# A change to a kernel

A Trainium2 kernel in raw Bass. Each change is traced through the code before it is run; then its result is given, and at the end why.

## The inputs

From the reference program:

~~~python
kernel_name = 'mk_sandwich_d1_jaxref_r8_0aab4e'
~~~

The reference program's inputs, by name, type and shape:

~~~text
L0_attn_input_states: float32 [4, 512, 512]
L0_attn_in_proj_w: float32 [18560, 512]
L0_attn_conv_w: float32 [10240, 1, 4]
L0_attn_conv_b: float32 [10240]
L0_attn_dt_bias: float32 [128]
L0_attn_A_log: float32 [128]
L0_attn_D: float32 [128]
L0_attn_norm_w: float32 [8192]
L0_attn_out_w: float32 [512, 8192]
L0_ffn_gate_w: float32 [8, 512]
L0_ffn_base_w: float32 [512, 512]
L0_ffn_base_b: float32 [512]
L0_ffn_lora_A: float32 [8, 16, 512]
L0_ffn_lora_B: float32 [8, 512, 16]
~~~

## The kernel

This version passes the check below. Parts that the changes do not touch are left out, as marked.

~~~python
from contextlib import ExitStack
import concourse.bass as bass
from concourse import mybir
F32 = mybir.dt.float32
F32R = mybir.dt.float32r
BF16 = mybir.dt.bfloat16
U32 = mybir.dt.uint32
ALU = mybir.AluOpType
ACT = mybir.ActivationFunctionType
P = 128
BATCH, SEQ, HID = 4, 512, 512
TOKENS = BATCH * SEQ
TILES = TOKENS // P
HEADS, HD, NS, GROUPS = 128, 64, 128, 8
HG = HEADS // GROUPS
HH = HG // 2
GW = HG * HD
HW = HH * HD
INTER = HEADS * HD
TAPS = 4
KT = HID // P
UT = 256
CU = UT // P
UNITS = TOKENS // UT
XC = GW // P
CT = XC + 2
GI = CU * 2
ITEMS = CT + GI
ORDER = [("tile", 0), ("tile", 1), ("tile", 2), ("tile", 3), ("tile", 4), ("gate", 0), ("tile", 5), ("tile", 6),
         ("gate", 1), ("tile", 7), ("tile", 8), ("tile", 9), ("gate", 2), ("gate", 3)]
AT_TILE = [ORDER.index(("tile", j)) for j in range(CT)]
AT_GATE = [ORDER.index(("gate", k)) for k in range(GI)]
NPRE = 4
STEPS = CU * 2
PAR = CT * (TAPS + 1) + XC
NARR = 5
WG = 2 * KT
PIECES = ([("c", j) for j in range(7)] + [("g", p) for p in range(WG)] + [("c", j) for j in range(7, CT)]
          + [("o", j) for j in range(XC)])
EPS = 1e-5
E, TOPK, RANK = 8, 2, 16
ER = E * RANK
SCALING = 32.0 / 16.0
DT, WDL, EC, CUM, DD = range(NARR)
def phase_inputs(nc, a, dr):
    with ExitStack() as ctx:
        def sb(name, shape, dt=F32):
            return ctx.enter_context(nc.sbuf_tensor(name, shape, dt))
        def pb(name):
            return ctx.enter_context(nc.psum_tensor(name, [P, 512], F32))
        def sem(name):
            return ctx.enter_context(nc.semaphore(name))
# ... lines 53 to 68 left out
        W = GROUPS * TILES * HG
# ... lines 70 to 110 left out
        NB = W // 512
        with nc.Block() as block:
            @block.sync
            def _(sp):
                sp.dma_start(wdt[:, :, :], a["wdt"]).then_inc(par_in, 16)
                for src, dst in ((a["dt_bias"], bias_b), (a["a_log"], alog_b), (a["d"], d_b)):
                    sp.dma_start(dst[:, :], src.partition_broadcast(P)).then_inc(par_in, 16)
                def load(t, i):
                    sp.dma_start(xin[:, i, :], x_v[bass.ds(t * P, P), :]).then_inc(x_in[i], 16)
                def store(n, i):
                    sp.wait_ge(lo_done, 2 * n + i + 1)
                    sp.dma_start(dr["xt"][bass.ds(n, 1), :, :, :, i * P:(i + 1) * P]
                                 .rearrange("o p l k t -> (o p) (l k) t"),
                                 xhl[:, i, :, :, :].rearrange("p l k t -> p (l k) t").bitcast(F32)).then_inc(xt_out[i], 16)
                load(0, 0)
                load(1, 1)
                with sp.Fori(0, TILES // 2 - 1) as n:
                    for i in range(2):
                        sp.wait_ge(normed, 2 * n + i + 1)
                        load(2 * n + 2 + i, i)
                        store(n, i)
                for i in range(2):
                    store(TILES // 2 - 1, i)
                sp.wait_ge(zeroed, 1)
                for t in range(TILES):
                    sp.dma_start(dr["acc"][t, :, :], zero[:, :]).then_inc(zero_out, 16)
                sp.wait_ge(v, 11 + 3)
                for g in range(GROUPS):
                    sp.dma_start(dr["tok"][g].rearrange("u p c a h -> p u (c a h)"),
                                 tok[:, g * TILES:(g + 1) * TILES, :, :]
                                 .rearrange("p (u c) a h -> p u (c a h)", c=CU)).then_inc(last_out, 16)
                sp.wait_ge(cum_t, NB + NB)
                for n in range(W // P):
                    sp.dma_start(dr["cum"][n * P:(n + 1) * P, :], cumT[:, n * P:(n + 1) * P]).then_inc(last_out, 16)
                sp.wait_ge(last_out, 16 * (GROUPS + W // P))
                sp.wait_ge(zero_out, 16 * TILES)
                sp.wait_ge(xt_out[0], 16 * (TILES // 2))
                sp.wait_ge(xt_out[1], 16 * (TILES // 2))
            @block.gpsimd
            def _(pool):
                pool.memset(zero[:, :], 0.0).then_inc(zeroed, 1)
                pool.memset(ident[:, :], 0.0).then_inc(consts, 1)
                pool.memset(incl[:, :], 1.0).then_inc(consts, 1)
                pool.memset(rest[:, :], 1.0).then_inc(consts, 1)
                pool.wait_ge(consts, 4)
                pool.affine_select(out=ident[:, :], in_=ident[:, :], compare_op=ALU.not_equal, fill=1.0,
                                   base=0, pattern=[[-1, P]], channel_multiplier=1).then_inc(consts, 1)
                pool.affine_select(out=incl[:, :], in_=incl[:, :], compare_op=ALU.is_ge, fill=0.0,
                                   base=0, pattern=[[1, P]], channel_multiplier=-1).then_inc(consts, 1)
                pool.affine_select(out=rest[:, :], in_=rest[:, :], compare_op=ALU.is_gt, fill=0.0,
                                   base=0, pattern=[[-1, P]], channel_multiplier=1).then_inc(consts, 1)
                with pool.Fori(0, TILES // 2) as n:
                    for i in range(2):
                        pool.wait_ge(stat, 4 * n + 2 * i + 2)
                        pool.tensor_tensor(rstd[:, i, :], mv[:, i, 1:2], eps_t[:, :], ALU.add).then_inc(var_eps, 1)
                        pool.wait_ge(var_eps, 2 * n + i + 1)
                        pool.tensor_tensor(rstd[:, i, :], rstd[:, i, :], mhalf[:, :], ALU.pow).then_inc(rstd_done, 1)
# ... lines 168 to 244 left out
            def _(act):
                with act.Fori(0, TILES // 2) as n:
                    for i in range(2):
                        act.wait_ge(turned, 2 * n + i + 1)
                        act.wait_ge(xt_out[i], 16 * n)
                        act.activation(xhl[:, i, 0, :, :].rearrange("p k t -> p (k t)"), pT[i][:, :],
                                       ACT.Copy).then_inc(hi_done, 1)
                act.wait_ge(v, 1)
                act.activation(e[:, :], e[:, :], ACT.Exp, scale=-1.0).then_inc(s, 1)
                act.wait_ge(v, 2)
                act.activation(ln[:, :], u[:, :], ACT.Ln).then_inc(s, 1)
                act.activation(a_b[:, :], alog_b[:, :], ACT.Exp).then_inc(s, 1)
                act.wait_ge(cum_t, NB)
                act.activation(tok[:, :, EC, :], cum[:, :].rearrange("p (n h) -> p n h", h=HG),
                               ACT.Exp).then_inc(s, 1)
                for n in range(NB):
                    act.wait_ge(cum_mm, NB)
                    last = act.activation(u[:, n * 512:(n + 1) * 512], pRn[n], ACT.Exp)
                last.then_inc(s, 1)
            @block.tensor
            def _(pe):
                pe.wait_ge(consts, 7)
                pe.wait_ge(par_in, 64)
                with pe.Fori(0, TILES // 2) as n:
                    for i in range(2):
                        pe.wait_ge(normed, 2 * n + i + 1)
                        for k in range(KT):
                            mm = pe.transpose(pT[i][:, k * P:(k + 1) * P], xn[:, i, k * P:(k + 1) * P], ident[:, :])
                        mm.then_inc(turned, 1)
                        pe.wait_ge(copied, 2 * n + i + 1)
                        for k in range(KT):
                            mm = pe.matmul(pD[i][:, 0:HEADS], xnT[:, i, k, :], wdt[:, k, :],
                                           start=(k == 0), stop=(k == KT - 1))
                        mm.then_inc(dt_mm, 1)
                pe.wait_ge(v, 12)
                pe.wait_ge(dt_raw, TILES)
                for n in range(NB):
                    part = slice(n * 512, (n + 1) * 512)
                    if n >= 2:
                        pe.wait_ge(cum_t, n - 1)
                    pe.matmul(pRn[n], rest[:, :], dA[:, part], start=True, stop=True)
                    pe.matmul(pC[n % 2][:, :], incl[:, :], dA[:, part], start=True, stop=True).then_inc(cum_mm, 1)
                pe.wait_ge(cum_t, NB)
                for n in range(NB):
                    if n >= 2:
                        pe.wait_ge(cum_t, NB + n - 1)
                    for j in range(512 // P):
                        c = n * 512 + j * P
                        mm = pe.transpose(pC[n % 2][:, j * P:(j + 1) * P], cum[:, c:c + P], ident[:, :])
                    mm.then_inc(cum_mm, 1)
def phase_mixer(nc, a, dr):
    with ExitStack() as ctx:
        def sb(name, shape, dt=F32):
            return ctx.enter_context(nc.sbuf_tensor(name, shape, dt))
        def pb(name):
            return ctx.enter_context(nc.psum_tensor(name, [P, 512], F32))
        def sem(name):
            return ctx.enter_context(nc.semaphore(name))
# ... lines 303 to 319 left out
        S = sb("S", [P, STEPS, HH, P])
# ... lines 321 to 323 left out
        xdt = sb("xdt", [P, HW])
# ... lines 325 to 339 left out
        pX, pI, pY, pS, pG, pO = (pb(n) for n in ("pX", "pI", "pY", "pS", "pG", "pO"))
# ... lines 341 to 353 left out
        def step_n(q, s, k):
            return 2 * STEPS * q + STEPS * s + k + 1
        def item_n(q, s, i):
            return 2 * ITEMS * q + ITEMS * s + i + 1
        def conv_n(q, s, j):
            return 2 * CT * q + CT * s + j + 1
        def pre_of(s, j):
            return (CT * s + j) % NPRE
        def chunk_n(q, s, c):
            return 2 * CU * q + CU * s + c + 1
        def unit_n(q, s):
            return 2 * q + s + 1
        def earlier(unit, k=0):
            return k > 0 or unit[1] == 1 or not isinstance(unit[0], int) or unit[0] > 0
        def has_inter(s, k):
            return not (s == 0 and k < 2)
        def has_state(s, k):
            return not (s == 1 and k >= 2)
        def inter_n(q, s, k):
            return 6 * q + STEPS * s + k - 1
        def state_n(q, s, k):
            return 6 * q + STEPS * s + k + 1
        def decay_n(q, s, k):
            return 4 * q + STEPS * s + k - 1
        def head_bc(t):
            return t.unsqueeze(2).broadcast_to([P, HH, HD])
        def by_head(t):
            return t.rearrange("p (h d) -> p h d", h=HH)
        def tok_of(s, k, arr):
            h = (k % 2) * HH
            return tok[:, s, k // 2, arr, h:h + HH]
        def slots(eng, body):
            body(None, (0, 0), 0, 0, False)
            with eng.Fori(0, GROUPS - 1) as g:
                with eng.Fori(0, BATCH - 1) as v:
                    q = g * BATCH + v
                    body((q, 0), (q, 1), g, v, False)
                    body((q, 1), (q + 1, 0), g, v, False)
                q = g * BATCH + BATCH - 1
                body((q, 0), (q, 1), g, BATCH - 1, True)
                body((q, 1), (q + 1, 0), g, BATCH - 1, True)
            g = GROUPS - 1
            with eng.Fori(0, BATCH - 1) as v:
                q = v + g * BATCH
                body((q, 0), (q, 1), g, v, False)
                body((q, 1), (q + 1, 0), g, v, False)
            q = GROUPS * BATCH - 1
            body((q, 0), (q, 1), g, BATCH - 1, False)
            body((q, 1), None, g, BATCH - 1, False)
        def raw_of(kind, j):
            return raw[:, PIECES.index((kind, j)) % 2, :]
        def raw_n(g, kind, j):
            return 16 * (len(PIECES) // 2 * g + PIECES.index((kind, j)) // 2 + 1)
        def wc_part(l, j):
            return Wc[:, l, j, :, :].rearrange("p k c -> p (k c)")
        def wg_part(l, p):
            half, k = divmod(p, KT)
            return Wg[:, l, k, half * HW:(half + 1) * HW]
        def norm_of(j):
            return par[:, CT * (TAPS + 1) + j:CT * (TAPS + 1) + j + 1]
        with nc.Block() as block:
            @block.sync
            def _(sp):
                split_of = {"c": (wc_lo, CT), "g": (wg_lo, WG), "o": (wo_lo, XC)}
                source = {"c": a["wc"], "g": a["wg"], "o": a["wo"]}
                def load_w(g, *which):
                    for n in which:
                        kind, j = PIECES[n]
                        many = split_of[kind][1]
                        if n >= 2 or not isinstance(g, int):
                            old_kind, old = PIECES[n - 2]
                            old_split, old_many = split_of[old_kind]
                            sp.wait_ge(old_split, old_many * (g if n >= 2 else g - 1) + old + 1)
                        sp.dma_start(raw[:, n % 2, :], source[kind][bass.ds(g * many + j, 1), :, :]
                                     .rearrange("o p n -> (o p) n")).then_inc(w_in[n % 2], 16)
                def load_xt(b, s):
                    sp.dma_start(xT[:, s, :, :, :].rearrange("p l k t -> p (l k t)").bitcast(F32),
                                 dr["xt"][bass.ds(2 * b + s, 1)].rearrange("o p l k t -> (o p) (l k t)")
                                 ).then_inc(xt_in[s], 16)
                def load_tok(g, b, s):
                    sp.dma_start(tok[:, s, :, :, :].rearrange("p c a h -> p (c a h)"),
                                 dr["tok_f"][bass.ds(g * UNITS + 2 * b + s, 1)]
                                 .rearrange("o p n -> (o p) n")).then_inc(tok_in[s], 16)
                def load_cum(g, b, s, k):
                    row = g * TILES * HG + (b * 4 + 2 * s + k // 2) * HG + (k % 2) * HH
                    sp.dma_start(S[:, k, :, :].rearrange("p h i -> p (h i)"),
                                 dr["cum"][bass.ds(row, HH), :].rearrange("h i -> (h i)")
                                 .partition_broadcast(P)).then_inc(cum_in[k], 16)
                def load_acc(w, v, c):
                    q, s = w
                    if earlier(w):
                        sp.wait_ge(acc_out[c], 32 * q + 16 * s)
                    sp.dma_start(acc[:, c, :], dr["acc"][bass.ds(4 * v + 2 * s + c, 1)]
                                 .rearrange("o p n -> (o p) n")).then_inc(acc_in[c], 16)
                def store_acc(w, v, c):
                    q, s = w
                    sp.wait_ge(acc_ok, chunk_n(q, s, c))
                    sp.dma_start(dr["acc"][bass.ds(4 * v + 2 * s + c, 1)].rearrange("o p n -> (o p) n"),
                                 acc[:, c, :]).then_inc(acc_out[c], 16)
                def body(w, u, g, v, reload):
                    if w is None:
                        sp.dma_start(params[:, :, :], a["params"]).then_inc(par_in, 16)
                        load_xt(0, 0)
                        load_tok(0, 0, 0)
                        load_w(0, 0, 1, 2)
                        load_xt(0, 1)
                        load_w(0, *range(3, len(PIECES)))
                        for k in range(STEPS):
                            load_cum(0, 0, 0, k)
                        return
                    q, s = w
                    has_next = not isinstance(v, int) or v < BATCH - 1
                    final = not has_next and not reload
                    if reload and s == 0:
                        load_w(g + 1, 0, 1)
                    ug, ub = (g, v) if s == 0 else (g, v + 1) if has_next else (g + 1, 0)
                    if u is not None and not final:
                        sp.wait_ge(item, item_n(u[0], u[1], -1))
                        load_xt(v + 1 if has_next else 0, s)
                    if u is not None:
                        if earlier(w):
                            sp.wait_ge(g_ok, step_n(q, s, -1))
                        load_tok(ug, ub, 1 - s)
                    for c in range(CU):
                        load_acc(w, v, c)
                    for k in range(STEPS):
                        if u is not None:
                            sp.wait_ge(intra, step_n(q, s, k))
                            load_cum(ug, ub, 1 - s, k)
                        if k == 3:
                            store_acc(w, v, 0)
                        if reload:
                            load_w(g + 1, *([(), (2, 3), (4, 5), (6, 7, 8)] if s == 0 else
                                            [(9, 10, 11, 12), (13, 14), (15, 16), (17, 18, 19)])[k])
                    if reload and s == 1:
                        load_w(g + 1, *range(20, len(PIECES)))
                    store_acc(w, v, 1)
                slots(sp, body)
                for c in range(CU):
                    sp.wait_ge(acc_out[c], 16 * GROUPS * TILES // 2)
            @block.tensor
            def _(pe):
                def project(u, i, g, fresh):
                    q, s = u
                    if i == 0:
                        pe.wait_ge(xt_in[s], 16 * q + 16)
                    kind, j = ORDER[i]
                    if fresh:
                        if kind == "tile":
                            pe.wait_ge(wc_lo, CT * g + j + 1)
                        else:
                            pe.wait_ge(wg_lo, WG * g + KT * (1 + j % 2))
                    if earlier(u, i // 2):
                        pe.wait_ge(taken, item_n(q, s, i - 2))
                    A = pA[i % 2]
                    n = 0
                    for k in range(KT):
                        for wl, xl in ((0, 0), (0, 1), (1, 0)):
                            if kind == "tile":
                                mm = pe.matmul(A[:, 0:UT], Wc[:, wl, j, k, :], xT[:, s, xl, k, :],
                                               start=(n == 0), stop=(n == 3 * KT - 1))
                            else:
                                half, c = j % 2, j // 2
                                mm = pe.matmul(A[:, :], xT[:, s, xl, k, c * P:(c + 1) * P],
                                               Wg[:, wl, k, half * HW:(half + 1) * HW],
                                               start=(n == 0), stop=(n == 3 * KT - 1))
                            n += 1
                    mm.then_inc(item, 1)
                def turn_x(w, k):
                    q, s = w
                    if k == 0:
                        pe.wait_ge(silued, conv_n(q, s, 5))
                    if k == 1:
                        pe.wait_ge(silued, conv_n(q, s, CT - 1))
                    if earlier(w, k):
                        pe.wait_ge(x_copied, step_n(q, s, k - 1))
                    for j in range(4):
                        mm = pe.transpose(pX[:, j * P:(j + 1) * P],
                                          hsT[:, s, (k % 2) * 4 + j, (k // 2) * P:(k // 2 + 1) * P], ident[:, :])
                    mm.then_inc(turned, 1)
                def score(w):
                    q, s = w
                    pe.wait_ge(silued, conv_n(q, s, 1))
                    if earlier(w):
                        pe.wait_ge(state_ok, state_n(q, s, -1) if s == 1 else 6 * q)
                    for c in range(CU):
                        part = slice(c * P, (c + 1) * P)
                        pe.matmul(pS[:, c * P:(c + 1) * P], bcT[:, s, 0, part], bcT[:, s, 1, part],
                                  start=True, stop=True)
                    for c in range(CU):
                        part = slice(c * P, (c + 1) * P)
                        mm = pe.transpose(pS[:, (CU + c) * P:(CU + c + 1) * P], bcT[:, s, 0, part], ident[:, :])
                    mm.then_inc(bg, 1)
                def scan(w, k):
                    q, s = w
                    pe.wait_ge(xdt_ok, step_n(q, s, k))
                    pe.wait_ge(s_ok, step_n(q, s, k))
                    if earlier(w, k):
                        pe.wait_ge(y_ok, step_n(q, s, k - 1))
                    for h in range(HH):
                        mm = pe.matmul(pY[:, h * HD:(h + 1) * HD], S[:, k, h, :], xdt[:, h * HD:(h + 1) * HD],
                                       start=True, stop=True)
                    mm.then_inc(intra, 1)
                    if has_inter(s, k):
                        pe.wait_ge(state_ok, state_n(q, s, k - 2))
                        half = (k % 2) * HW
                        pe.matmul(pI[:, :], bcT[:, s, 1, (k // 2) * P:(k // 2 + 1) * P],
                                  state[:, half:half + HW], start=True, stop=True).then_inc(inter, 1)
                    if has_state(s, k):
                        pe.wait_ge(xw_ok, state_n(q, s, k))
                        if k == 0:
                            pe.wait_ge(bgc, unit_n(q, s))
                        else:
                            pe.wait_ge(state_ok, state_n(q, s, k - 1))
                        pe.matmul(pS[:, :], Bt[:, k // 2, :], xw[:, :], start=True, stop=True).then_inc(states, 1)
                def turn_g(w, k):
                    q, s = w
                    pe.wait_ge(g_ok, step_n(q, s, k))
                    if earlier(w, k):
                        pe.wait_ge(g_lo, step_n(q, s, k - 1))
                    for j in range(4):
                        mm = pe.transpose(pG[:, j * P:(j + 1) * P], gg[:, j * P:(j + 1) * P], ident[:, :])
                    mm.then_inc(g_turned, 1)
                def output(w, g, k):
                    q, s = w
                    if s == 0 and k < 2:
                        pe.wait_ge(wo_lo, XC * g + 4 * k + 4)
                    if k % 2 == 0 and earlier(w, k):
                        pe.wait_ge(acc_ok, chunk_n(q, s, k // 2 - 1))
                    pe.wait_ge(g_lo, step_n(q, s, k))
                    n = 0
                    for j in range(4):
                        for gl, wl in ((0, 0), (0, 1), (1, 0)):
                            mm = pe.matmul(pO[:, :], gT[:, gl, j, :], Wo[:, wl, (k % 2) * 4 + j, :],
                                           start=(k % 2 == 0 and n == 0), stop=(k % 2 == 1 and n == 11))
                            n += 1
                    mm.then_inc(o_mm, 1)
                def body(w, u, g, v, reload):
                    fresh = u is not None and u[1] == 0 and (w is None or reload)
                    ug = g if w is None else g + 1
                    def items(*which):
                        if u is not None:
                            for i in which:
                                project(u, i, ug, fresh)
                    if w is None:
                        items(*range(ITEMS))
                        score(u)
                        turn_x(u, 0)
                        return
                    scan(w, 0)
                    turn_x(w, 1)
                    items(0, 1, 2, 3)
                    scan(w, 1)
                    turn_x(w, 2)
                    turn_g(w, 0)
                    items(4, 5)
                    output(w, g, 0)
                    scan(w, 2)
                    turn_x(w, 3)
                    turn_g(w, 1)
                    items(6, 7, 8)
                    output(w, g, 1)
                    scan(w, 3)
                    turn_g(w, 2)
                    items(9, 10)
                    output(w, g, 2)
                    items(11)
                    turn_g(w, 3)
                    if u is not None:
                        score(u)
                        turn_x(u, 0)
                    items(12)
                    output(w, g, 3)
                    items(13)
                pe.wait_ge(consts, 4)
                slots(pe, body)
            @block.scalar
            def _(act):
                def hi_c(g, j, used):
                    n = PIECES.index(("c", j)) % 2
                    act.wait_ge(w_in[n], raw_n(g, "c", j))
                    if used is not None:
                        act.wait_ge(item, used)
                    act.activation(wc_part(0, j), raw_of("c", j), ACT.Copy).then_inc(wc_hi, 1)
                def hi_g(g, p, used):
                    act.wait_ge(w_in[PIECES.index(("g", p)) % 2], raw_n(g, "g", p))
                    if used is not None:
                        act.wait_ge(item, used)
                    act.activation(wg_part(0, p), raw_of("g", p), ACT.Copy).then_inc(wg_hi, 1)
                def hi_o(g, j, used):
                    if j == 0:
                        act.wait_ge(par_ok, g + 1)
                    act.wait_ge(w_in[PIECES.index(("o", j)) % 2], raw_n(g, "o", j))
                    if used is not None:
                        act.wait_ge(o_mm, used)
                    act.activation(Wo[:, 0, j, :], raw_of("o", j), ACT.Copy, scale=norm_of(j)).then_inc(wo_hi, 1)
                def take(u, i):
                    q, s = u
                    kind, j = ORDER[i]
                    act.wait_ge(item, item_n(q, s, i))
                    if kind == "gate":
                        half, c = j % 2, j // 2
                        if earlier(u):
                            act.wait_ge(g_ok, step_n(q, s, 2 * c + half) - STEPS)
                        act.activation(sgate[:, c, half * HW:(half + 1) * HW], pA[i % 2][:, :],
                                       ACT.Silu).then_inc(taken, 1)
                        return
                    n = 2 * CT * q + CT * s + j
                    if earlier(u, j // NPRE):
                        act.wait_ge(conved, n + 1 - NPRE)
                    act.activation(pre[:, pre_of(s, j), TAPS - 1:], pA[i % 2][:, 0:UT], ACT.Copy).then_inc(taken, 1)
                def silu(u, j):
                    q, s = u
                    act.wait_ge(conved, conv_n(q, s, j))
                    out = bcT[:, s, j, :] if j < 2 else hsT[:, s, j - 2, :]
                    act.activation(out, conv[:, j % 2, :], ACT.Silu).then_inc(silued, 1)
                def copy_x(w, k):
                    q, s = w
                    act.wait_ge(turned, step_n(q, s, k))
                    if earlier(w, k):
                        act.wait_ge(xD_ok, step_n(q, s, k - 1))
                    act.activation(xtok[:, :], pX[:, :], ACT.Copy).then_inc(x_copied, 1)
                def relu(w, k):
# ... lines 677 to 679 left out
                    act.wait_ge(cum_in[k], 32 * q + 16 * s + 16)
                    if has_inter(s, k) and has_state(s, k):
                        act.activation(cdec[:, k, :], S[:, k, :, P - 1], ACT.Copy).then_inc(cum_last, 1)
                        act.wait_ge(cum_last, decay_n(q, s, k))
# ... lines 684 to 688 left out
                def decay(w, k):
                    q, s = w
                    act.wait_ge(relued, step_n(q, s, k))
                    if has_inter(s, k) and has_state(s, k):
                        act.activation(cdec[:, k, :], cdec[:, k, :], ACT.Exp).then_inc(cdec_ok, 1)
                    act.activation(S[:, k, :, :], S[:, k, :, :], ACT.Exp, scale=-1.0).then_inc(exped, 1)
                def square(w, k):
                    q, s = w
                    act.wait_ge(g_ok, step_n(q, s, k))
                    act.activation(sq[:, :], gg[:, :], ACT.Square, scale=GW ** -0.5,
                                   accum_out=ss[:, k:k + 1]).then_inc(squared, 1)
                def hi(w, k):
                    q, s = w
                    act.wait_ge(g_turned, step_n(q, s, k))
                    if earlier(w, k):
                        act.wait_ge(o_mm, step_n(q, s, k - 1))
                    act.activation(gT[:, 0, :, :].rearrange("p j t -> p (j t)"), pG[:, :],
                                   ACT.Copy).then_inc(g_hi, 1)
                def body(w, u, g, v, reload):
                    def proj(*which):
                        if u is not None:
                            for i in which:
                                take(u, i)
                    def act_on(*which):
                        if u is not None:
                            for j in which:
                                silu(u, j)
                    def new_c(slot, *which):
                        if reload and w[1] == slot:
                            for j in which:
                                hi_c(g + 1, j, item_n(w[0], 1, AT_TILE[j]))
                    def new_g(*which):
                        if reload and w[1] == 1:
                            for p in which:
                                hi_g(g + 1, p, item_n(w[0], 1, AT_GATE[2 + p // KT]))
                    def new_o(*which):
                        if reload and w[1] == 1:
                            for j in which:
                                hi_o(g + 1, j, step_n(w[0], 1, 2 + j // 4))
# ... lines 728 to 805 left out
            def _(dve):
                def lo_c(g, j):
                    dve.wait_ge(wc_hi, CT * g + j + 1)
                    dve.tensor_sub(wc_part(1, j), raw_of("c", j), wc_part(0, j).bitcast(F32)).then_inc(wc_lo, 1)
                def lo_o(g, j):
                    dve.wait_ge(wo_hi, XC * g + j + 1)
                    dve.scalar_tensor_tensor(out=Wo[:, 1, j, :], in0=raw_of("o", j), scalar=norm_of(j),
                                             in1=Wo[:, 0, j, :].bitcast(F32), op0=ALU.mult,
                                             op1=ALU.subtract).then_inc(wo_lo, 1)
                def convolve(u, j):
# ... lines 816 to 822 left out
                    dve.tensor_copy(pre[:, r, 0:TAPS - 1],
                                    zero3[:, :] if s == 0 else tails[:, j, :]).then_inc(pre_ok, 1)
                    dve.tensor_scalar(conv[:, b, :], pre[:, r, TAPS - 1:], tp(TAPS - 1), tp(TAPS),
                                      ALU.mult, ALU.add).then_inc(tap, 1)
# ... lines 827 to 837 left out
                def mask_scores(w):
                    q, s = w
                    dve.wait_ge(bg, unit_n(q, s))
                    dve.tensor_tensor(Gm[:, :, :], pS[:, 0:CU * P].rearrange("p (c i) -> p c i", c=CU),
                                      mask[:, :].unsqueeze(1).broadcast_to([P, CU, P]), ALU.mult)
                    dve.tensor_copy(Bt[:, :, :].rearrange("p c n -> p (c n)"),
                                    pS[:, CU * P:2 * CU * P]).then_inc(bgc, 1)
                def scores(w, k):
                    q, s = w
                    if k == 0:
                        dve.wait_ge(bgc, unit_n(q, s))
                    dve.wait_ge(exped, step_n(q, s, k))
                    dve.tensor_tensor(S[:, k, :, :], S[:, k, :, :],
                                      Gm[:, k // 2, :].unsqueeze(1).broadcast_to([P, HH, P]),
                                      ALU.mult).then_inc(s_ok, 1)
                def sums(w, k):
                    q, s = w
                    if earlier(w, k):
                        dve.wait_ge(g_ok, step_n(q, s, k - 1))
                    dve.wait_ge(xD_ok, step_n(q, s, k))
                    dve.wait_ge(intra, step_n(q, s, k))
                    ins = dve.tensor_tensor(ya[:, :], pY[:, :], xD[:, :], ALU.add)
                    if has_inter(s, k):
                        dve.wait_ge(inter, inter_n(q, s, k))
                        ins = dve.tensor_tensor(by_head(yb[:, :]), by_head(pI[:, :]),
                                                head_bc(tok_of(s, k, EC)), ALU.mult)
                    ins.then_inc(y_ok, 1)
                def update(w, k):
                    q, s = w
                    if not has_state(s, k):
                        return
                    half = slice((k % 2) * HW, (k % 2) * HW + HW)
                    dve.wait_ge(states, state_n(q, s, k))
                    if has_inter(s, k):
                        dve.wait_ge(decayed, decay_n(q, s, k))
                        dve.tensor_tensor(state[:, half], pS[:, :], state[:, half], ALU.add).then_inc(state_ok, 1)
                    else:
                        dve.tensor_copy(state[:, half], pS[:, :]).then_inc(state_ok, 1)
                def lo(w, k):
                    q, s = w
                    dve.wait_ge(g_hi, step_n(q, s, k))
                    dve.tensor_sub(gT[:, 1, :, :].rearrange("p j t -> p (j t)"), pG[:, :],
                                   gT[:, 0, :, :].rearrange("p j t -> p (j t)").bitcast(F32)).then_inc(g_lo, 1)
                def accumulate(w, c):
                    q, s = w
                    dve.wait_ge(o_mm, step_n(q, s, 2 * c + 1))
                    dve.wait_ge(r_ok, chunk_n(q, s, c))
                    dve.wait_ge(acc_in[c], 32 * q + 16 * s + 16)
                    dve.scalar_tensor_tensor(out=acc[:, c, :], in0=pO[:, :], scalar=rv[:, c:c + 1],
                                             in1=acc[:, c, :], op0=ALU.mult, op1=ALU.add).then_inc(acc_ok, 1)
                def body(w, u, g, v, reload):
                    def conv(*which):
                        if u is not None:
                            for j in which:
                                convolve(u, j)
                    def new_c(slot, *which):
                        if reload and w[1] == slot:
                            for j in which:
                                lo_c(g + 1, j)
                    def new_o(*which):
                        if reload and w[1] == 1:
                            for j in which:
                                lo_o(g + 1, j)
                    if w is None:
                        for j in range(5):
                            lo_c(0, j)
                            convolve(u, j)
                        for j in range(5, CT):
                            lo_c(0, j)
                        for j in range(XC):
                            lo_o(0, j)
                        for j in range(5, CT):
                            convolve(u, j)
                        mask_scores(u)
                        for k in range(STEPS):
                            scores(u, k)
                        return
                    if reload and w[1] == 1:
                        dve.tensor_copy(par[:, :], params[:, bass.ds(g + 1, 1), :]
                                        .rearrange("p o n -> p (o n)")).then_inc(par_ok, 1)
                        dve.wait_ge(par_ok, g + 2)
                    sums(w, 0)
                    conv(0)
                    update(w, 0)
                    conv(1, 2)
                    sums(w, 1)
                    lo(w, 0)
                    update(w, 1)
                    conv(3)
                    new_c(0, 0, 1)
                    conv(4)
                    sums(w, 2)
                    lo(w, 1)
                    update(w, 2)
                    conv(5)
                    new_c(0, 2, 3)
                    conv(6)
                    new_c(1, 7)
                    accumulate(w, 0)
                    sums(w, 3)
                    lo(w, 2)
                    update(w, 3)
                    new_c(1, 8, 9)
                    conv(7)
                    new_c(0, 4)
                    conv(8, 9)
                    lo(w, 3)
                    if u is not None:
                        mask_scores(u)
                    new_c(0, 5, 6)
                    if u is not None:
                        for k in range(STEPS):
                            scores(u, k)
                    new_o(0, 1, 2, 3)
                    accumulate(w, 1)
                    new_o(4, 5, 6, 7)
                dve.memset(zero3[:, :], 0.0)
                dve.memset(eps_t[:, :], EPS)
                dve.memset(mhalf[:, :], -0.5).then_inc(consts, 1)
                dve.wait_ge(par_in, 16)
                dve.tensor_copy(par[:, :], params[:, 0, :]).then_inc(par_ok, 1)
                dve.wait_ge(par_ok, 1)
                dve.wait_ge(consts, 4)
                slots(dve, body)
            @block.gpsimd
            def _(pool):
                def times(w, dst, k, arr):
                    return pool.tensor_tensor(by_head(dst[:, :]), by_head(xtok[:, :]),
                                              head_bc(tok_of(w[1], k, arr)), ALU.mult)
                def scale_x(w, k):
                    q, s = w
                    pool.wait_ge(x_copied, step_n(q, s, k))
                    if k == 0:
                        pool.wait_ge(tok_in[s], 16 * q + 16)
                    if earlier(w, k):
                        pool.wait_ge(intra, step_n(q, s, k - 1))
                    times(w, xdt, k, DT).then_inc(xdt_ok, 1)
                    if has_state(s, k):
                        if k > 0 or s == 1:
                            pool.wait_ge(states, state_n(q, s, k - 1))
                        elif earlier(w):
                            pool.wait_ge(states, 6 * q)
                        times(w, xw, k, WDL).then_inc(xw_ok, 1)
                    if earlier(w, k):
                        pool.wait_ge(y_ok, step_n(q, s, k - 1))
                    times(w, xD, k, DD).then_inc(xD_ok, 1)
                def gate(w, k):
                    q, s = w
                    pool.wait_ge(y_ok, step_n(q, s, k))
                    if has_inter(s, k):
                        pool.tensor_tensor(ya[:, :], ya[:, :], yb[:, :], ALU.add).then_inc(y_sum, 1)
                        pool.wait_ge(y_sum, inter_n(q, s, k))
                    if earlier(w, k):
                        pool.wait_ge(g_turned, step_n(q, s, k - 1))
                        pool.wait_ge(squared, step_n(q, s, k - 1))
# ... lines 993 to 996 left out
                def decay_state(w, k):
                    q, s = w
                    if not (has_inter(s, k) and has_state(s, k)):
                        return
                    half = slice((k % 2) * HW, (k % 2) * HW + HW)
                    pool.wait_ge(inter, inter_n(q, s, k))
                    pool.wait_ge(cdec_ok, decay_n(q, s, k))
                    pool.tensor_tensor(by_head(state[:, half]), by_head(state[:, half]),
                                       head_bc(cdec[:, k, :]), ALU.mult).then_inc(decayed, 1)
                def norm(w, c):
                    q, s = w
                    n = chunk_n(q, s, c - 1)
                    pool.wait_ge(squared, step_n(q, s, 2 * c + 1))
                    if earlier(w, c):
                        pool.wait_ge(acc_ok, n)
                    pool.tensor_tensor(rv[:, c:c + 1], ss[:, 2 * c:2 * c + 1], ss[:, 2 * c + 1:2 * c + 2],
                                       ALU.add).then_inc(ss_sum, 1)
                    pool.wait_ge(ss_sum, 2 * n + 1)
                    pool.tensor_tensor(rv[:, c:c + 1], rv[:, c:c + 1], eps_t[:, :], ALU.add).then_inc(ss_sum, 1)
                    pool.wait_ge(ss_sum, 2 * n + 2)
                    pool.tensor_tensor(rv[:, c:c + 1], rv[:, c:c + 1], mhalf[:, :], ALU.pow).then_inc(r_ok, 1)
                def lo_g(g, p):
                    pool.wait_ge(wg_hi, WG * g + p + 1)
                    pool.tensor_tensor(wg_part(1, p), raw_of("g", p), wg_part(0, p).bitcast(F32),
                                       ALU.subtract).then_inc(wg_lo, 1)
                def body(w, u, g, v, reload):
                    if w is None:
                        for p in range(WG):
                            lo_g(0, p)
                        scale_x(u, 0)
                        return
                    def new_g(*which):
                        if reload and w[1] == 1:
                            for p in which:
                                lo_g(g + 1, p)
                    new_g(0, 1)
                    for k in range(STEPS):
                        if k < STEPS - 1:
                            scale_x(w, k + 1)
                        if k == 0:
                            new_g(2, 3)
                        decay_state(w, k)
                        if k == 1:
                            new_g(4, 5)
                        gate(w, k)
                        if k == 1:
                            new_g(6, 7)
                        if k == 2:
                            norm(w, 0)
                    if u is not None:
                        scale_x(u, 0)
                    norm(w, 1)
# ... lines 1049 to 1056 left out
def phase_experts(nc, a, dr, out):
    with ExitStack() as ctx:
        def sb(name, shape, dt=F32):
            return ctx.enter_context(nc.sbuf_tensor(name, shape, dt))
        def pb(name):
            return ctx.enter_context(nc.psum_tensor(name, [P, 512], F32))
        def sem(name):
            return ctx.enter_context(nc.semaphore(name))
        NR = E + ER
# ... lines 1066 to 1074 left out
        NB = 4
# ... lines 1076 to 1105 left out
        with nc.Block() as block:
            @block.sync
            def _(sp):
                sp.dma_start(base[:, :, :], a["base"]).then_inc(par_in, 16)
                sp.dma_start(rl[:, :, :], a["rl"]).then_inc(par_in, 16)
                sp.dma_start(lb[:, :], a["lb"]).then_inc(par_in, 16)
                sp.dma_start(bias[:, :], a["base_b"].partition_broadcast(P)).then_inc(par_in, 16)
                def load(n, p):
                    for i in range(2):
                        t, j = 4 * n + 2 * p + i, 2 * p + i
                        sp.dma_start(y[:, j, :], dr["acc"][bass.ds(t, 1)]
                                     .rearrange("o p n -> (o p) n")).then_inc(pair_in[p], 16)
                        sp.dma_start(x[:, j, :], a["x"][bass.ds(t * P, P), :]).then_inc(pair_in[p], 16)
                def store(n, p):
                    for i in range(2):
                        t = 4 * n + 2 * p + i
                        sp.wait_ge(done, t + 1)
                        sp.dma_start(out[bass.ds(t * P, P), :], fo[:, i, :]).then_inc(pair_out[i], 16)
                load(0, 0)
                load(0, 1)
                with sp.Fori(0, TILES // NB - 1) as n:
                    for p in range(2):
                        store(n, p)
                        load(n + 1, p)
                for p in range(2):
                    store(TILES // NB - 1, p)
                for i in range(2):
                    sp.wait_ge(pair_out[i], 16 * (TILES // 2))
            @block.gpsimd
            def _(pool):
                pool.memset(ident[:, :], 0.0).then_inc(consts, 1)
                pool.memset(eidx[:, :], 0.0).then_inc(consts, 1)
                pool.wait_ge(consts, 3)
                pool.affine_select(out=ident[:, :], in_=ident[:, :], compare_op=ALU.not_equal, fill=1.0,
                                   base=0, pattern=[[-1, P]], channel_multiplier=1).then_inc(consts, 1)
                pool.iota(eidx[:, :], pattern=[[1, E]], base=0, channel_multiplier=0,
                          allow_small_or_imprecise_dtypes=True).then_inc(consts, 1)
                with pool.Fori(0, TILES // NB) as n:
                    for c in range(2 * 3 * 2):
                        which, i = (c // 2) % 3, c % 2
                        pool.wait_ge(var_ok, 12 * n + c + 1)
                        pool.tensor_tensor(rs[:, i, which:which + 1], mv[:, i, which, 1:2], eps_t[:, :],
                                           ALU.add).then_inc(rsum, 1)
                        pool.wait_ge(rsum, 12 * n + c + 1)
                        pool.tensor_tensor(rs[:, i, which:which + 1], rs[:, i, which:which + 1], mhalf[:, :],
                                           ALU.pow).then_inc(rstd_ok, 1)
            @block.scalar
            def _(act):
                with act.Fori(0, TILES // NB) as n:
                    for p in range(2):
                        for i in range(2):
                            act.wait_ge(turned, 4 * n + 2 * p + i + 1)
                            act.activation(xnT[:, i, :, :].rearrange("p k t -> p (k t)"), pT[i][:, :],
                                           ACT.Copy).then_inc(xT_ok, 1)
                        for i in range(2):
                            act.wait_ge(gap_ok, 4 * n + 2 * p + i + 1)
                            act.activation(ex[:, i, :], gap[:, i, :], ACT.Exp).then_inc(ex_ok, 1)
                        for i in range(2):
                            act.wait_ge(low_turned, 4 * n + 2 * p + i + 1)
                            act.activation(lowT[:, i, :], pL[i][0:ER, 0:P], ACT.Copy).then_inc(lowT_ok, 1)
            @block.tensor
            def _(pe):
                pe.wait_ge(consts, 5)
                pe.wait_ge(par_in, 64)
                with pe.Fori(0, TILES // NB) as n:
                    for p in range(2):
                        t0 = 4 * n + 2 * p
                        for i in range(2):
                            pe.wait_ge(xn_ok, t0 + i + 1)
                            for k in range(KT):
                                mm = pe.transpose(pT[i][:, k * P:(k + 1) * P], xn[:, i, k * P:(k + 1) * P],
                                                  ident[:, :])
                            mm.then_inc(turned, 1)
                        for i in range(2):
                            pe.wait_ge(xT_ok, t0 + i + 1)
                            for k in range(KT):
                                mm = pe.matmul(pR[i][:, 0:NR], xnT[:, i, k, :], rl[:, k, :],
                                               start=(k == 0), stop=(k == KT - 1))
                            mm.then_inc(routed, 1)
                        for i in range(2):
                            for k in range(KT):
                                pe.matmul(pF[i][:, :], xnT[:, i, k, :], base[:, k, :], start=(k == 0), stop=False)
                        for i in range(2):
                            pe.wait_ge(low_ok, t0 + i + 1)
                            pe.transpose(pL[i][0:ER, 0:P], low[:, i, :], ident[:, :]).then_inc(low_turned, 1)
                        for i in range(2):
                            pe.wait_ge(lowT_ok, t0 + i + 1)
                            pe.matmul(pF[i][:, :], lowT[:, i, :], lb[:, :], start=False, stop=True).then_inc(ffn, 1)
            @block.vector
            def _(dve):
# ... lines 1196 to 1199 left out
                PER_BODY = NB * 17
                with dve.Fori(0, TILES // NB) as n:
                    at = [0]
                    def step(ins):
                        ins.then_inc(v, 1)
                        at[0] += 1
                        dve.wait_ge(v, PER_BODY * n + at[0])
                    def variance(i, which, src):
                        step(dve.bn_stats(stats[:, i, :], src))
                        dve.memset(junk[:, :], 0.0)
                        dve.bn_aggr(mv[:, i, which, :], stats[:, i, :]).then_inc(var_ok, 1)
                    for p in range(2):
                        t0 = 4 * n + 2 * p
# ... lines 1213 to 1262 left out
def program(nc, a, out):
    dr = {
        "xt": nc.dram_tensor("scratch_xt", [UNITS, P, 2, KT, UT], F32).ap(),
        "tok": nc.dram_tensor("scratch_tok", [GROUPS, UNITS, P, CU, NARR, HG], F32).ap(),
        "cum": nc.dram_tensor("scratch_cum", [GROUPS * TILES * HG, P], F32).ap(),
        "acc": nc.dram_tensor("scratch_acc", [TILES, P, HID], F32).ap(),
    }
    dr["tok_f"] = dr["tok"].rearrange("g u p c a h -> (g u) p (c a h)")
    phase_inputs(nc, a, dr)
    phase_mixer(nc, a, dr)
    phase_experts(nc, a, dr, out)
def kernel(**inputs):
# ... lines 1275 to 1284 left out
    def channels(t):
        n = t.shape[-1]
        x, b, cc = (t[lo:hi].reshape(GROUPS, -1, P, n) for lo, hi in (
            (0, INTER), (INTER, INTER + GROUPS * NS), (INTER + GROUPS * NS, INTER + 2 * GROUPS * NS)))
        return _np.concatenate([b, cc, x], axis=1)
# ... lines 1290 to 1310 left out
    aps = {n: nc.dram_tensor("in_" + n, t.shape, _mybir.dt.from_np(t.dtype), kind="ExternalInput").ap()
           for n, t in arrays.items()}
    out = nc.dram_tensor("out", [TOKENS, HID], _mybir.dt.float32, kind="ExternalOutput").ap()
# ... lines 1314 to 1317 left out
~~~

## The check

Each version is built for the chip and then run in the instruction-level simulator with its race detector on. The run must end, and the outputs must be finite and agree with the reference within bounds. A version can fail by a data race, a semaphore race, a deadlock, NaN or inf, wrong values, a read of memory that it has not written, or a refusal by the build. The simulator fills memory that was never written with NaN and refuses most reads of bytes that still belong to an earlier tile. The race detector takes semaphore waits and drains, with what follows from them, as order. Queue order serves between TensorE's matmuls and transposes, except in the row-tile case below; on another engine it does not order a compute instruction's write after an earlier compute instruction's read, whatever the distance. It also counts as data races, when nothing orders them, two engines on one PSUM bank and 32-partition quadrant, reads included; two matmuls from different row tiles of one tiling mode into one bank and quadrant; and two Pool instructions in which different Q7 cores both read or both write the same 16 partitions, the cores being counted from each operand's start partition. A wait on an engine's compute instruction covers its earlier compute instructions. Most reads of SBUF or PSUM bytes last written under another tensor's name are refused, padding included.

## Change 1, to the kernel above

~~~diff
--- before.py
+++ after.py
@@ -493,7 +493,7 @@
                     sp.wait_ge(acc_out[c], 16 * GROUPS * TILES // 2)
             @block.tensor
             def _(pe):
-                def project(u, i, g, fresh):
+                def project(u, i, g, fresh, also=None):
                     q, s = u
                     if i == 0:
                         pe.wait_ge(xt_in[s], 16 * q + 16)
@@ -518,6 +518,8 @@
                                                Wg[:, wl, k, half * HW:(half + 1) * HW],
                                                start=(n == 0), stop=(n == 3 * KT - 1))
                             n += 1
+                            if also is not None and n > 3 * KT - HH:
+                                intra_head(*also, n - 3 * KT + HH - 1)
                     mm.then_inc(item, 1)
                 def turn_x(w, k):
                     q, s = w
@@ -544,16 +546,19 @@
                         part = slice(c * P, (c + 1) * P)
                         mm = pe.transpose(pS[:, (CU + c) * P:(CU + c + 1) * P], bcT[:, s, 0, part], ident[:, :])
                     mm.then_inc(bg, 1)
+                def intra_head(w, k, h):
+                    q, s = w
+                    if h == 0:
+                        pe.wait_ge(xdt_ok, step_n(q, s, k))
+                        pe.wait_ge(s_ok, step_n(q, s, k))
+                        if earlier(w, k):
+                            pe.wait_ge(y_ok, step_n(q, s, k - 1))
+                    mm = pe.matmul(pY[:, h * HD:(h + 1) * HD], S[:, k, h, :], xdt[:, h * HD:(h + 1) * HD],
+                                   start=True, stop=True)
+                    if h == HH - 1:
+                        mm.then_inc(intra, 1)
                 def scan(w, k):
                     q, s = w
-                    pe.wait_ge(xdt_ok, step_n(q, s, k))
-                    pe.wait_ge(s_ok, step_n(q, s, k))
-                    if earlier(w, k):
-                        pe.wait_ge(y_ok, step_n(q, s, k - 1))
-                    for h in range(HH):
-                        mm = pe.matmul(pY[:, h * HD:(h + 1) * HD], S[:, k, h, :], xdt[:, h * HD:(h + 1) * HD],
-                                       start=True, stop=True)
-                    mm.then_inc(intra, 1)
                     if has_inter(s, k):
                         pe.wait_ge(state_ok, state_n(q, s, k - 2))
                         half = (k % 2) * HW
@@ -587,18 +592,22 @@
                             mm = pe.matmul(pO[:, :], gT[:, gl, j, :], Wo[:, wl, (k % 2) * 4 + j, :],
                                            start=(k % 2 == 0 and n == 0), stop=(k % 2 == 1 and n == 11))
                             n += 1
+                            if k < STEPS - 1 and n > 12 - HH:
+                                intra_head(w, k + 1, n - 12 + HH - 1)
                     mm.then_inc(o_mm, 1)
                 def body(w, u, g, v, reload):
                     fresh = u is not None and u[1] == 0 and (w is None or reload)
                     ug = g if w is None else g + 1
-                    def items(*which):
+                    def items(*which, also=None):
                         if u is not None:
                             for i in which:
-                                project(u, i, ug, fresh)
+                                project(u, i, ug, fresh, also)
                     if w is None:
                         items(*range(ITEMS))
                         score(u)
                         turn_x(u, 0)
+                        for h in range(HH):
+                            intra_head(u, 0, h)
                         return
                     scan(w, 0)
                     turn_x(w, 1)
@@ -624,7 +633,7 @@
                         turn_x(u, 0)
                     items(12)
                     output(w, g, 3)
-                    items(13)
+                    items(13, also=(u, 0))
                 pe.wait_ge(consts, 4)
                 slots(pe, body)
             @block.scalar
@@ -920,22 +929,22 @@
                     conv(0)
                     update(w, 0)
                     conv(1, 2)
+                    lo(w, 0)
                     sums(w, 1)
-                    lo(w, 0)
                     update(w, 1)
                     conv(3)
                     new_c(0, 0, 1)
                     conv(4)
+                    lo(w, 1)
                     sums(w, 2)
-                    lo(w, 1)
                     update(w, 2)
                     conv(5)
                     new_c(0, 2, 3)
                     conv(6)
                     new_c(1, 7)
                     accumulate(w, 0)
+                    lo(w, 2)
                     sums(w, 3)
-                    lo(w, 2)
                     update(w, 3)
                     new_c(1, 8, 9)
                     conv(7)
~~~

### Trace

1. Hunks in order.
 - `project` gains `also`; after `n += 1` it can issue `intra_head`, writing bank pY between the last pA matmuls.
 - New `intra_head(w, k, h)` holds the waits on `xdt_ok`, `s_ok`, `y_ok`, the pY matmul and the `intra` increment. `scan` loses all of these and keeps `inter` (pI) and `states` (pS).
 - `output(w, g, k)` for k = 0, 1, 2 issues the eight heads of step k+1 between its last eight pO matmuls.
 - `items` passes `also`; the prologue adds eight heads of step 0 after `turn_x(u, 0)`.
 - `items(13)` becomes `items(13, also=(u, 0))`.
 - DVE: `lo(w, 0)`, `lo(w, 1)`, `lo(w, 2)` each move ahead of `sums(w, 1)`, `sums(w, 2)`, `sums(w, 3)`. They read pG and gT hi, write gT lo and increment `g_lo`.

2. Head indices. In `project`, 3*KT = 12 and HH = 8, so `n > 4` gives n = 5..12 and h = n - 12 + 8 - 1 = 0..7. In `output`, `n > 12 - HH` gives the same 0..7. Each step gets eight heads and one increment at h = 7. The helper's `mm` is local, so `mm.then_inc(item, 1)` and `mm.then_inc(o_mm, 1)` still attach to the last pA or pO matmul. For `u = None`, `items` does nothing, so `(None, 0)` is never unpacked. Counts close.

3. Does the interleaving spoil an accumulation? The head writes pY with `start=True, stop=True`, while the open group is in pA or pO, other banks. The Trainium skill's PSUM page says `first_mm` clears only the bank holding the output, on the quadrants written. pA and pO keep their bits. The eight heads use disjoint 64-column ranges of pY, and each is a single complete matmul, so clearing pY's bits between heads loses nothing.

4. `scan` lost `y_ok`, which also protected pI: is the pI write now free to hit the bank while DVE reads it in `sums(w, k-1)`? The heads of step k come earlier on PE than `scan(w, k)`: output(w, k-1) for k = 1..3, item 13 or the prologue for k = 0. Head 0 waits `y_ok, step_n(q, s, k - 1)`, whose increment is on the final read in `sums`. The pI write stays behind that wait.

5. pY itself: head 0 of k+1 needs `y_ok` of k, incremented after DVE's pY read. xdt: Pool's `scale_x(w, k)` waits `intra, step_n(q, s, k - 1)` before rewriting xdt, and the head waits `xdt_ok`. S: sp waits `intra` before `load_cum`. The same semaphores still surround the moved matmuls.

6. First cycle question, the ordinary body. output(w, 0) waits `g_lo` of step 0 and contains intra of step 1. `sums(w, 1)` needs that intra. With `lo(w, 0)` ahead of it, DVE posts `g_lo` before blocking. `lo(w, 0)` needs `g_hi`, which comes after `turn_g(w, 0)`, after Pool's `gate(w, 0)`, after `y_ok` of step 0. Pool's preceding `scale_x(w, 1)` needs `x_copied` of step 1, intra 0, states 0 and y_ok 0, all available. The printed edges for k = 0 close; the ACT body order is left out, so nothing is concluded about its placement of `relu` and `hi`.

7. Steps 1 and 2 similarly. PE: scan(w,2), turn_x(w,3), turn_g(w,1), items(6,7,8), output(w,1) with intra 2. DVE: lo(w,1), then sums(w,2), then conv(5), conv(6), accumulate(w,0), lo(w,2), sums(w,3). `accumulate(w, 0)` needs `o_mm` of step 1, posted by output(w,1), and `r_ok`, which needs Pool's scale_x(w,3) and gate(w,2); both need only intra 2 and y_ok 2 beyond x_copied, states and earlier work. Step 2 of output then waits `acc_ok` chunk 0, posted before lo(w,2). This chain is acyclic without reload.

8. The reload bodies must be checked separately, since items wait on fresh weights. Take the first: g = 0, q = 3, w = (3, 1), u = (4, 0), reload true. `fresh = u is not None and u[1] == 0 and (w is None or reload)` is true, and ug = 1. In `project`, a tile waits `wc_lo, CT * g + j + 1` with g = 1.
 - Items 0..4 are tiles 0..4; item 6 is tile 5 and item 7 tile 6. Weights c0..c6 are split by `new_c(0, ...)` in the body with w = (3, 0).
 - Item 5 is gate 0, needing g0..g3; Pool's new_g(2, 3) comes after scale_x(w, 1).
 - Item 8 is gate 1, needing g4..g7; new_g(6, 7) follows gate(w, 1), which needs y_ok 1, hence intra 1, issued in output(w, 0) before item 8.
 - Item 9 is tile 7, needing c7; `new_c(1, 7)` follows sums(w, 2), needing intra 2, issued in output(w, 1) before item 9.

9. Item 10 is `("tile", 8)`. It waits `wc_lo` >= 10*1 + 8 + 1 = 19. Who raises the count to 19? `lo_c(1, 8)`, from `new_c(1, 8, 9)` on DVE. The DVE order there is `lo(w, 2)`, `sums(w, 3)`, `update(w, 3)`, `new_c(1, 8, 9)`. Before it only c0..c7 of group 1 are split, so the count is 18.

10. `sums(w, 3)` runs `dve.wait_ge(intra, step_n(q, s, k))`: step_n(3, 1, 3) = 8*3 + 4 + 3 + 1 = 32. Before the change PE ran scan(w, 3), with that increment, ahead of items(9, 10). Now the 32nd increment is inside output(w, g, 2), from `intra_head(w, k + 1, ...)` with k = 2. PE's order is `scan(w, 3)`, `turn_g(w, 2)`, `items(9, 10)`, `output(w, g, 2)`.

11. Could another source let either side through? `intra` is incremented only at head 7 of each step: one in the prologue, then steps in order, so it stands at 31 after output(w, g, 1). `wc_lo` is incremented only by `lo_c`, in DVE program order. PE at item 10 waits for 19 with 18 reached; DVE at sums(w, 3) waits for 32 with 31 reached. Neither wait depends on timing or on ACT's unseen order.

12. Remaining place: item 13 with intra of (u, 0). It needs `xdt_ok` from Pool's scale_x(u, 0), after gate(w, 3), and `s_ok` from scores(u, 0), both ahead of `accumulate(w, 1)` and `norm(w, 1)`. turn_x(u, 0) and score(u) precede it on PE. The printed edges give no further cycle here.

13. Forecast: no race or value fault was found in the moved matmuls; pI is the riskiest and step 4 covers it. The certain fault is the cycle of steps 9 to 11. In the first weight reload, PE should stop at tile 8 waiting for `wc_lo`, and DVE at `sums(w, 3)` waiting for `intra`, on every schedule. A deadlock is expected.

Verdict before the run: it deadlocks (chance of passing: 3 in 100).

### Result

The version failed with a data race.

~~~text
PsumBankConflict: PSUM bank conflict (core 0): DVE READ(pI) and the earlier PE WRITE(pI) both use PSUM bank 3, partitions 0-31, and nothing orders them: the earlier instruction is PE instruction #509 and engine DVE is only synchronized with PE instructions through #508.
Prior Instruction I-1762 :  PE Matmult wait:S[state_ok]>=R[PE_tmp_1589] out=[dt.float32@pI_set:[[512, 128], [1, 512]]] in=[dt.float32@state_set+512:[[1024, 128], [1, 512]], dt.float32@bcT_set+384:[[1024, 128], [1, 128]]] start_tensor_calc=True stop_tensor_calc=True tile_size=(128, 128) tile_position=(0, 0)  update:S[inter]++1
Current Instruction I-6831 : DVE TensorTensor wait:S[inter]>=R[DVE_tmp_6714] out=[dt.float32@yb_set:[[512, 128], [1, 512]]] in=[dt.float32@pI_set:[[512, 128], [1, 512]], dt.float32@tok_set+112:[[320, 128], [1, 8], [0, 64]]] op=AluOpType.mult  update:S[y_ok]++1
~~~

## Trying a fix

PE's #509 is `scan(w, 3)` writing pI (`bcT` +384, `state` +512); DVE's read uses `tok` +112, the EC slice of step 2. `sums(w, 2)` is ordered only behind #508, head 7 of step 2 in `output(w, g, 1)`. Step 4 errs: `scan(w, 3)` precedes `output(w, g, 2)`, which holds step 3's `y_ok` wait. Removing that wait from `scan` freed pI. It must return before every pI write.

Steps 9 to 11 still hold: item 10 blocks intra 3. Placing it after `output(w, g, 2)` breaks that cycle; the old DVE order already required `hi(w, 2)` before `take` of item 10. Piece 17, tile 9, also loads behind intra 3 on sp; ACT's left-out `hi_c` for it likely stands near, possibly before `hi(w, 2)`, so it moves to k = 2.

~~~diff
--- before.py
+++ after.py
@@ -485,5 +485,5 @@
                         if reload:
                             load_w(g + 1, *([(), (2, 3), (4, 5), (6, 7, 8)] if s == 0 else
-                                            [(9, 10, 11, 12), (13, 14), (15, 16), (17, 18, 19)])[k])
+                                            [(9, 10, 11, 12), (13, 14), (15, 16, 17), (18, 19)])[k])
                     if reload and s == 1:
                         load_w(g + 1, *range(20, len(PIECES)))
@@ -562,4 +562,5 @@
                     if has_inter(s, k):
                         pe.wait_ge(state_ok, state_n(q, s, k - 2))
+                        pe.wait_ge(y_ok, step_n(q, s, k - 1))
                         half = (k % 2) * HW
                         pe.matmul(pI[:, :], bcT[:, s, 1, (k // 2) * P:(k // 2 + 1) * P],
@@ -625,7 +626,7 @@
                     scan(w, 3)
                     turn_g(w, 2)
-                    items(9, 10)
+                    items(9)
                     output(w, g, 2)
-                    items(11)
+                    items(10, 11)
                     turn_g(w, 3)
                     if u is not None:
~~~

Each pI write now follows the previous step's `y_ok`, whose heads are already issued, so the wait adds no cycle. Intra 3 no longer depends on tile 8, and piece 17 waits only for tile 7's split, posted before `lo(w, 2)`. The remaining risk is ACT's left-out order: `take` of item 13 ahead of `decay(u, 0)`, or `hi(w, 2)` behind work that needs `sums(w, 3)`, would deadlock. A pass is somewhat likelier than not. Chance of passing: 66 in 100.

The patched version passed the check.

The run confirms the three edits together; the patched version was not run on a chip. It cures the race and keeps every moved head. At s = 1, k = 0 the new wait repeats one that head 0 already made. Item 10 no longer stands between `turn_g(w, 2)` and `output(w, g, 2)`. The move of piece 17 rests on a guess at left-out ACT lines; no run shows that it was needed.

## Why change 1 failed

The deciding rule, in the check and the Trainium skill's PSUM page, is that two engines on one bank and quadrant need order. Before the change the `y_ok` wait at the top of `scan` gave it. `state_ok`, the wait left before the pI matmul, is posted by an `update` that comes before the `sums` in question. That page reports a collision error and wrong read data, so a chip is exposed to harm too.

The trace in hindsight. Step 4 went wrong: "The heads of step k come earlier on PE than `scan(w, k)`: output(w, k-1) for k = 1..3". The body prints `scan(w, 1)` before `output(w, g, 0)`, `scan(w, 2)` before `output(w, g, 1)` and `scan(w, 3)` before `output(w, g, 2)`. Step 10 lists that last order itself, yet step 4 was not corrected, and step 13 repeats that pI is covered. Writing each body call beside the head it contains would have shown the missing wait in the first unit.

The deadlock of steps 9 to 11 holds on the printed lines, but no run showed it. It arises only at the first reload, after the race in an earlier unit, so the ranking was wrong as well. The patched version does not have it: `output(w, g, 2)`, with the heads of step 3, comes before item 10.

To carry over. When a wait moves out of a helper together with one of its matmuls, list every other access the wait guarded, here the pI write. Compare the wait's new place in the body's call order with each of those accesses.
